# A change to a kernel

A Trainium2 kernel in Tile for eight cores. Each change is traced through the code before it is run; then its result is given, and at the end why.

## The inputs

From the reference program:

~~~python
kernel_name = 'mk_seq_preln_d1_jaxref_r4_f49497'
_drawn_inputs = setup_float32
def setup_float32(seed: int=0):
    np.random.seed(seed)
    _w = jnp.asarray
    def _L0_attn_setup():
        import jax, jax.numpy as jnp
        import numpy as np
        D_MODEL = 512
        GN_EPS = 1e-05
        key = jax.random.key(0)
        ks = jax.random.split(key, 6)
        B, T, D = (4, 512, D_MODEL)
        s = 1.0 / np.sqrt(D)
        return {'x': jax.random.normal(ks[0], (B, T, D), dtype=jnp.float32), 'Wr': jax.random.normal(ks[1], (D, D), dtype=jnp.float32) * s, 'Wk': jax.random.normal(ks[2], (D, D), dtype=jnp.float32) * s, 'Wv': jax.random.normal(ks[3], (D, D), dtype=jnp.float32) * s, 'Wo': jax.random.normal(ks[4], (D, D), dtype=jnp.float32) * s, 'decay': jnp.ones((D,), dtype=jnp.float32) * 0.99, 'gn_weight': jnp.ones((D,), dtype=jnp.float32), 'gn_bias': jnp.zeros((D,), dtype=jnp.float32)}
    _L0_attn_in = _L0_attn_setup()
    def _L0_ffn_setup():
        import jax, jax.numpy as jnp
        import numpy as np
        E = 64
        K = 4
        H = 512
        I = 384
        C = 64
        B, S = (1, 512)
        key = jax.random.key(0)
        ks = jax.random.split(key, 8)
        sh = 1.0 / np.sqrt(H).astype(np.float32)
        si = 1.0 / np.sqrt(I).astype(np.float32)
        return {'x': jax.random.normal(ks[0], (B, S, H), jnp.float32), 'w_router': jax.random.normal(ks[1], (E, H), jnp.float32) * sh, 'w_gate': jax.random.normal(ks[2], (E, H, I), jnp.float32) * sh, 'w_up': jax.random.normal(ks[3], (E, H, I), jnp.float32) * sh, 'w_down': jax.random.normal(ks[4], (E, I, H), jnp.float32) * si, 'w_sh_gate': jax.random.normal(ks[5], (H, I), jnp.float32) * sh, 'w_sh_up': jax.random.normal(ks[6], (H, I), jnp.float32) * sh, 'w_sh_down': jax.random.normal(ks[7], (I, H), jnp.float32) * si}
    _L0_ffn_in = _L0_ffn_setup()
    _d = {'L0_attn_x': _L0_attn_in['x'], 'L0_attn_Wr': _L0_attn_in['Wr'], 'L0_attn_Wk': _L0_attn_in['Wk'], 'L0_attn_Wv': _L0_attn_in['Wv'], 'L0_attn_Wo': _L0_attn_in['Wo'], 'L0_attn_decay': _L0_attn_in['decay'], 'L0_attn_gn_weight': _L0_attn_in['gn_weight'], 'L0_attn_gn_bias': _L0_attn_in['gn_bias'], 'L0_ffn_w_router': _L0_ffn_in['w_router'], 'L0_ffn_w_gate': _L0_ffn_in['w_gate'], 'L0_ffn_w_up': _L0_ffn_in['w_up'], 'L0_ffn_w_down': _L0_ffn_in['w_down'], 'L0_ffn_w_sh_gate': _L0_ffn_in['w_sh_gate'], 'L0_ffn_w_sh_up': _L0_ffn_in['w_sh_up'], 'L0_ffn_w_sh_down': _L0_ffn_in['w_sh_down']}
    _x0 = _d['L0_attn_x']
    _d['L0_attn_x'] = jax.random.normal(jax.random.fold_in(jax.random.key(0), 1), (2, 1024, 512), dtype=_x0.dtype)
    del _x0
    return _d
def setup_float32(seed=0):
    import zlib
    import numpy as np
    out = dict(_drawn_inputs(seed))
    spreads = {'L0_attn_decay': (0.9900000095367432, 0.2),
     'L0_attn_gn_weight': (1.0, 0.2),
     'L0_attn_gn_bias': (0.0, 0.1)}
    factors = {}
    for name, (base, spread) in spreads.items():
        noise = np.random.default_rng([zlib.crc32(name.encode()), seed]).standard_normal(out[name].shape)
        drawn = base * np.exp(spread * noise) if base else spread * noise
        out[name] = jnp.asarray(drawn.astype(out[name].dtype))
    for name, factor in factors.items():
        out[name] = (out[name] * factor).astype(out[name].dtype)
    return out
def setup_inputs():
    return {k: jnp.asarray(v).astype(jnp.bfloat16) for k, v in setup_float32(0).items()}
~~~

## The kernel

This version passes the check below.

~~~python
import math
import ml_dtypes
import numpy as np
import concourse.bass as bass
from concourse import mybir
F32 = mybir.dt.float32
BF = mybir.dt.bfloat16
FP16 = mybir.dt.float16
I16 = mybir.dt.int16
U32 = mybir.dt.uint32
A = mybir.AluOpType
ACTF = mybir.ActivationFunctionType
AX = mybir.AxisListType
GROUPS = [list(range(8))]
MESH = ("core_a", "core_b", "hbm")
LN_1E10 = math.log(1e10)
def input_shard_spec():
    return {
        "L0_attn_x": (None, MESH, None),
        "L0_ffn_w_gate": (MESH, None, None),
        "L0_ffn_w_up": (MESH, None, None),
        "L0_ffn_w_down": (MESH, None, None),
    }
def _tables():
    p = np.arange(128)
    ident = np.eye(128, dtype=np.float32)
    tri = -(p[:, None] > p[None, :]).astype(np.float32) - 4096.0 * ident
    ones = np.ones((128, 128), np.float32)
    rm = np.ones((128, 8, 16), np.float32)
    rm[:, :, 0] = 0
    dm = np.zeros((128, 8, 8), np.float32)
    for s in range(128):
        dm[s, :, s % 8] = 1
    base = np.zeros((2, 8, 8), np.float32)
    for r in range(8):
        for e in range(8):
            base[:, r, e] = (e // 2) * 1024 + r * 128 + (e % 2) * 64
    base = np.tile(base.reshape(1, 128), (128, 1))
    io1 = np.tile(np.arange(1, 129, dtype=np.float32)[None], (128, 1))
    tab = np.concatenate([tri, ones, rm.reshape(128, 128), base, dm.reshape(128, 64)], 1)
    idt = np.concatenate([ident, io1], 1)
    pid = np.zeros((8, 128, 20), np.float32)
    for s in range(8):
        pid[s, :, 0] = s * 128 - 1
        for r in range(8):
            if r < s:
                pid[s, :, 4 + r] = 128 * (s - 1 - r)
                pid[s, :, 12 + r] = 1.0
    sel = np.zeros((4, 128, 128), np.float32)
    for q in range(4):
        for a in range(16):
            for e in range(8):
                sel[q, a * 8 + e, (e % 2) * 64 + 4 * a + q] = 1
    row = np.zeros((128, 8, 16), np.float32)
    for t in range(16):
        row[:, :, t] = (t * 128 + p)[:, None]
    h16 = np.concatenate([sel.transpose(1, 0, 2).reshape(128, 512), row.reshape(128, 128)], 1)
    return idt.astype(ml_dtypes.bfloat16), tab.astype(ml_dtypes.bfloat16), pid, h16.astype(np.float16)
def kernel(tc, ins, outs):
    nc = tc.nc
    V, S, G, T, D = nc.vector, nc.scalar, nc.gpsimd, nc.tensor, nc.sync
    out = outs[0]
    x = ins["L0_attn_x"]
    id_np, tab_np, pid_np, h16_np = _tables()
    id_d = nc.inline_tensor(id_np)
    tab_d = nc.inline_tensor(tab_np)
    pid_d = nc.inline_tensor(pid_np)
    h16_d = nc.inline_tensor(h16_np)
    with (
        tc.tile_pool(name="c", bufs=1) as cp,
        tc.tile_pool(name="w", bufs=2) as wp,
        tc.tile_pool(name="ps", bufs=6, space=bass.MemoryType.PSUM) as pp,
        tc.tile_pool(name="pa", bufs=1, space=bass.MemoryType.PSUM) as pa,
        tc.tile_pool(name="dr", bufs=1, space=bass.MemoryType.DRAM) as dp,
        tc.manual_schedule(),
    ):
        cnt = [0]
        def ps(shape, dt=F32):
            cnt[0] += 1
            return pp.tile(shape, dt, tag="ps", name=f"ps{cnt[0]}")
        def sb(shape, dt, name, tag=None):
            return cp.tile(shape, dt, name=name, tag=tag or name)
        def tmp(shape, dt, name):
            cnt[0] += 1
            return wp.tile(shape, dt, name=f"{name}{cnt[0]}", tag=name)
        def after(dma, inst):
            tc.add_manual_dep(
                dma.ins,
                inst.ins.name,
                mybir.DependencyInfo(mybir.DependencyClass.Sync, mybir.DependencyReason.DATA),
                reason="pace weight loads",
            )
        rec_c = sb([128, 8, 8], F32, "rec_c")
        rec_s = sb([128, 8, 4], F32, "rec_s")
        Wr = sb([128, 8, 16], BF, "Wr")
        rq = sb([128, 8, 16], BF, "rq")
        xall = dp.tile([2048, 512], BF, name="xall")
        yall = dp.tile([4100, 512], BF, name="yall")
        xs = sb([128, 2, 512], BF, "xs")
        idt = sb([128, 256], BF, "idt")
        decr = sb([4, 128], BF, "decr")
        gvr = sb([8, 128], BF, "gvr")
        wrt_raw = sb([64, 512], BF, "wrt_raw")
        tab = sb([128, 576], BF, "tab")
        h16 = sb([128, 640], FP16, "h16")
        raw = sb([128, 4, 4, 512], BF, "raw", tag="big16")
        W = {}
        D.dma_start(out=xs[:, 0, :], in_=x[0])
        S.dma_start(out=decr[:], in_=ins["L0_attn_decay"].rearrange("(c p) -> c p", p=128))
        S.dma_start(out=idt[:], in_=id_d[:, :])
        D.dma_start(out=xs[:, 1, :], in_=x[1])
        for i, n in enumerate(("Wk", "Wv", "Wr", "Wo")):
            W[n] = raw[:, i]
            D.dma_start(out=W[n], in_=ins["L0_attn_" + n].rearrange("(c p) d -> p c d", p=128))
        D.dma_start(out=wrt_raw[:], in_=ins["L0_ffn_w_router"][:, :])
        D.dma_start(out=tab[:], in_=tab_d[:, :])
        ident, io1 = idt[:, 0:128], idt[:, 128:256]
        tri, ones, rmask = tab[:, 0:128], tab[:, 128:256], tab[:, 256:384]
        base, dmask = tab[:, 384:512], tab[:, 512:576]
        sel, myrow = h16[:, 0:512], h16[:, 512:640]
        shg = sb([128, 4, 384], BF, "shg")
        shu = sb([128, 4, 384], BF, "shu")
        shd = sb([128, 3, 512], BF, "shd")
        wg = [sb([128, 4, 384], BF, f"wg{e}") for e in range(8)]
        wu = [sb([128, 4, 384], BF, f"wu{e}") for e in range(8)]
        wd = [sb([128, 3, 512], BF, f"wd{e}") for e in range(8)]
        pend = []
        for e in range(8):
            pend.append((wg[e], ins["L0_ffn_w_gate"][e].rearrange("(p c) i -> p c i", c=4)))
            pend.append((wu[e], ins["L0_ffn_w_up"][e].rearrange("(p c) i -> p c i", c=4)))
            pend.append((wd[e], ins["L0_ffn_w_down"][e].rearrange("(c p) h -> p c h", p=128)))
        pend.insert(6, (shg, ins["L0_ffn_w_sh_gate"].rearrange("(c p) i -> p c i", p=128)))
        pend.insert(7, (shu, ins["L0_ffn_w_sh_up"].rearrange("(c p) i -> p c i", p=128)))
        pend.insert(8, (shd, ins["L0_ffn_w_sh_down"].rearrange("(c p) h -> p c h", p=128)))
        pend.insert(9, (h16, h16_d[:, :]))
        def load_experts(n, inst=None):
            for k in range(n):
                if not pend:
                    return
                dst, src = pend.pop(0)
                d = D.dma_start(out=dst[:], in_=src)
                if inst is not None and k == 0:
                    after(d, inst)
        zt = sb([128, 512], BF, "zt")
        V.memset(zt[:], 0.0)
        acc = [pa.tile([128, 512], F32, name=f"acc{b}") for b in range(2)]
        def warm(n, cols=512):
            for _ in range(n):
                T.matmul(acc[1][:, 0:cols], lhsT=zt[:, 0:128], rhs=zt[:, 0:cols], start=True, stop=True)
        eps = sb([128, 2], F32, "eps")
        G.memset(eps[:], -0.5)
        pid = G.partition_id()
        pt = sb([128, 20], F32, "pt")
        G.dma_start(out=pt[:], in_=pid_d[bass.ds(pid, 1), :, :].rearrange("o p f -> (o p) f"))
        for i, n in enumerate(("gn_weight", "gn_bias")):
            G.dma_start(out=gvr[4 * i : 4 * i + 4, :], in_=ins["L0_attn_" + n].rearrange("(c p) -> c p", p=128))
        S.preload_act_table_set("natural_log_exp_and_others")
        warm(8)
        cc = tc.collective(
            replica_groups=GROUPS,
            shared_outs=[rec_c[:], rec_s[:], Wr[:], rq[:], xall[0:1024], xall[1024:2048]],
            sems=6,
        )
        with cc as c1:
            xn = sb([128, 2, 512], BF, "xn")
            mv1 = sb([128, 2, 2], F32, "mv1")
            rs1 = sb([128, 2], F32, "rs1")
            dp_ = ps([128, 4], BF)
            T.transpose(dp_[:], decr[:], ident[0:4, 0:4])
            warm(2)
            dec = sb([128, 4], F32, "dec")
            st0 = tmp([128, 6], F32, "bn")
            st1 = tmp([128, 6], F32, "bn")
            V.bn_stats(st0[:], xs[:, 0, :])
            V.tensor_scalar(dec[:], dp_[:], -1.0, 80.0, A.mult, A.min)
            S.activation(out=dec[:], in_=dec[:], func=ACTF.Exp)
            V.bn_stats(st1[:], xs[:, 1, :])
            V.bn_aggr(mv1[:, 0, :], st0[:])
            V.bn_aggr(mv1[:, 1, :], st1[:])
            V.tensor_scalar(dec[:], dec[:], 1.0, None, A.add)
            V.tensor_scalar(rs1[:], mv1[:, :, 1], 1e-5, None, A.add)
            G.tensor_tensor(rs1[:], rs1[:], eps[:], A.pow)
            V.reciprocal(dec[:], dec[:])
            V.tensor_scalar(dec[:], dec[:], 1e-7, None, A.max)
            logd = sb([128, 4], F32, "logd")
            S.activation(out=logd[:], in_=dec[:], func=ACTF.Ln)
            for b in range(2):
                V.tensor_scalar(
                    xn[:, b, :], xs[:, b, :], mv1[:, b, 0:1], rs1[:, b : b + 1], A.subtract, A.mult
                )
            WT = {n: sb([128, 4, 512], BF, "T" + n) for n in ("Wk", "Wv", "Wr", "Wo")}
            def wtrans(n, h):
                t = ps([128, 2, 512], BF)
                for dc in range(2):
                    for ec in range(4):
                        d0 = (2 * h + dc) * 128
                        T.transpose(t[:, dc, ec * 128 : (ec + 1) * 128], W[n][:, ec, d0 : d0 + 128], ident)
                return WT[n][:, 2 * h : 2 * h + 2, :], t[:]
            w0 = wtrans("Wk", 0)
            w1 = wtrans("Wk", 1)
            S.copy(*w0)
            V.tensor_copy(*w1)
            xnT = sb([128, 4, 256], BF, "xnT")
            t = ps([128, 4, 256], BF)
            for c in range(4):
                for b in range(2):
                    T.transpose(t[:, c, b * 128 : (b + 1) * 128], xn[:, b, c * 128 : (c + 1) * 128], ident)
            V.tensor_copy(xnT[:], t[:])
            Dt = sb([128, 4, 128], F32, "Dt")
            Gt = sb([128, 4, 128], F32, "Gt")
            cG = sb([128, 4], F32, "cG")
            coef = sb([128, 8, 4], F32, "coef")
            G.tensor_tensor(
                Dt[:], io1.unsqueeze(1).to_broadcast([128, 4, 128]),
                logd[:].unsqueeze(2).to_broadcast([128, 4, 128]), A.mult,
            )
            G.tensor_tensor(
                coef[:], pt[:, 4:12].unsqueeze(2).to_broadcast([128, 8, 4]),
                logd[:].unsqueeze(1).to_broadcast([128, 8, 4]), A.mult,
            )
            V.tensor_scalar(cG[:], logd[:], pt[:, 0:1], LN_1E10, A.mult, A.add)
            S.activation(out=cG[:], in_=cG[:], func=ACTF.Exp)
            S.activation(out=Dt[:], in_=Dt[:], func=ACTF.Exp)
            S.activation(out=coef[:], in_=coef[:], func=ACTF.Exp)
            for c in range(4):
                G.tensor_scalar(Gt[:, c, :], Dt[:, c, :], cG[:, c : c + 1], 1.0, A.mult, A.min)
            w0 = wtrans("Wv", 0)
            w1 = wtrans("Wv", 1)
            S.copy(*w0)
            V.tensor_copy(*w1)
            warm(2)
            S.preload_act_table_set("sigmoid_and_others")
            load_experts(7)
            gvp = ps([128, 8], BF)
            T.transpose(gvp[:], gvr[:], ident[0:8, 0:8])
            vecf = sb([128, 2, 4], F32, "vecf")
            V.tensor_copy(vecf[:].rearrange("p i c -> p (i c)"), gvp[:])
            Sl = sb([128, 4, 2, 128], F32, "Sl")
            def kv_mm(c):
                kp = ps([128, 2, 256])
                for i, n in ((1, "Wv"), (0, "Wk")):
                    for dc in range(4):
                        T.matmul(
                            kp[:, i, :], lhsT=WT[n][:, dc, c * 128 : (c + 1) * 128], rhs=xnT[:, dc, :],
                            start=(dc == 0), stop=(dc == 3),
                        )
                return kp
            def kv_rest(c, kp):
                gb = Gt[:, c, :].unsqueeze(1).to_broadcast([128, 2, 128])
                kv = tmp([128, 2, 128], F32, "kv")
                vg = tmp([128, 2, 128], F32, "vg")
                if c == 0:
                    V.tensor_tensor(vg[:], kp[:, 1, :].rearrange("p (b t) -> p b t", b=2), gb, A.mult)
                else:
                    vs = tmp([128, 2, 128], F32, "vs")
                    S.copy(vs[:].rearrange("p b t -> p (b t)"), kp[:, 1, :])
                    G.tensor_tensor(vg[:], vs[:], gb, A.mult)
                V.tensor_tensor(kv[:], vg[:], kp[:, 0, :].rearrange("p (b t) -> p b t", b=2), A.mult)
                for b in range(2):
                    last = V.tensor_tensor_scan(
                        Sl[:, c, b, :], dec[:, c : c + 1].to_broadcast([128, 128]), kv[:, b, :], 0.0, A.mult, A.add
                    )
                return last
            R = sb([128, 4, 2, 128], F32, "R")
            rS = sb([128, 4, 2, 128], F32, "rS")
            rD = sb([128, 4, 2, 128], F32, "rD")
            def r_mm(c):
                rp = ps([128, 256])
                for dc in range(4):
                    T.matmul(
                        rp[:], lhsT=WT["Wr"][:, dc, c * 128 : (c + 1) * 128], rhs=xnT[:, dc, :],
                        start=(dc == 0), stop=(dc == 3),
                    )
                return S.activation(
                    out=R[:, c, :, :].rearrange("p b t -> p (b t)"), in_=rp[:], func=ACTF.Sigmoid
                )
            k0 = kv_mm(0)
            k1 = kv_mm(1)
            kv_rest(0, k0)
            kv_rest(1, k1)
            w0 = wtrans("Wr", 0)
            S.copy(*w0)
            k2 = kv_mm(2)
            kv_rest(2, k2)
            w1 = wtrans("Wr", 1)
            S.copy(*w1)
            k3 = kv_mm(3)
            kv_rest(3, k3)
            snd_c = sb([128, 8], F32, "snd_c")
            snd_i = V.tensor_copy(snd_c[:].rearrange("p (c b) -> p c b", b=2), Sl[:, :, :, 127])
            G.tensor_tensor(coef[:], coef[:], pt[:, 12:20].unsqueeze(2).to_broadcast([128, 8, 4]), A.mult)
            for c in range(4):
                r_last = r_mm(c)
            load_experts(5, snd_i)
            inc = c1.remote_dma_broadcast_einops(
                rec_c[:], snd_c[:], remote_sem=c1.sems[0], repeat="R p f -> S p R f"
            )
            c1.wait_inc(c1.sems[0], inc, acquire=[rec_c[:]])
            for c in range(4):
                V.tensor_tensor(rS[:, c], R[:, c], Sl[:, c], A.mult)
            for c in range(4):
                (G if c < 2 else V).tensor_tensor(
                    rD[:, c], R[:, c], Dt[:, c, :].unsqueeze(1).to_broadcast([128, 2, 128]), A.mult
                )
            gbb = sb([128, 4, 128], BF, "gbb")
            G.tensor_copy(gbb[:], vecf[:, 1, :].unsqueeze(2).to_broadcast([128, 4, 128]))
            onesf = sb([128, 128], F32, "onesf")
            G.memset(onesf[:], 1.0 / (1024 * 512))
            w0 = wtrans("Wo", 0)
            w1 = wtrans("Wo", 1)
            S.copy(*w0)
            S.copy(*w1)
            WTs = sb([128, 4, 512], BF, "WTs")
            for c in range(2):
                G.tensor_scalar(WTs[:, c, :], WT["Wo"][:, c, :], vecf[:, 0, c : c + 1], None, A.mult)
            wrT = sb([128, 4, 64], F32, "wrT")
            wrTb = sb([128, 4, 64], BF, "wrTb")
            twr = ps([128, 4, 64], BF)
            for c in range(4):
                T.transpose(twr[:, c, :], wrt_raw[:, c * 128 : (c + 1) * 128], ident[0:64, 0:64])
            S.copy(wrTb[:], twr[:])
            warm(4)
            ce = sb([128, 8, 8], F32, "ce")
            V.tensor_tensor(
                ce[:].rearrange("p (c b) r -> p r c b", b=2),
                rec_c[:].rearrange("p r (c b) -> p r c b", b=2),
                coef[:].unsqueeze(3).to_broadcast([128, 8, 4, 2]),
                A.mult,
            )
            carry = sb([128, 8], F32, "carry")
            V.tensor_reduce(carry[:], ce[:], axis=AX.X, op=A.add)
            Ob = sb([128, 4, 2, 128], BF, "Ob")
            stat = sb([128, 2, 2, 4], F32, "stat")
            for b in range(2):
                for c in range(4):
                    V.scalar_tensor_tensor(
                        Ob[:, c, b, :], rD[:, c, b, :], carry[:, 2 * c + b : 2 * c + b + 1], rS[:, c, b, :],
                        A.mult, A.add, accum_out=stat[:, 0, b, c : c + 1],
                    )
                    jk = tmp([128, 128], BF, "jk")
                    S.activation(
                        out=jk[:], in_=Ob[:, c, b, :], func=ACTF.Square, accum_out=stat[:, 1, b, c : c + 1]
                    )
            for c in (2, 3):
                V.tensor_scalar(WTs[:, c, :], WT["Wo"][:, c, :], vecf[:, 0, c : c + 1], None, A.mult)
            vp = ps([128, 512])
            for c in range(4):
                T.matmul(vp[:], lhsT=gbb[:, c, :], rhs=WT["Wo"][:, c, :], start=(c == 0), stop=(c == 3))
            swp = ps([128, 64])
            for c in range(4):
                T.matmul(swp[:], lhsT=ones, rhs=wrTb[:, c, :], start=(c == 0), stop=(c == 3))
            warm(4)
            t = ps([128, 16])
            T.matmul(t[:], lhsT=onesf[:], rhs=stat[:].rearrange("p s b c -> p (s b c)"), start=True, stop=True)
            snd_s = sb([128, 4], F32, "snd_s")
            snd_i = V.tensor_reduce(snd_s[:], t[:].rearrange("p (k c) -> p k c", c=4), axis=AX.X, op=A.add)
            inc = c1.remote_dma_broadcast_einops(
                rec_s[:], snd_s[:], remote_sem=c1.sems[1], repeat="R p f -> S p R f"
            )
            c1.wait_inc(c1.sems[1], inc, acquire=[rec_s[:]])
            load_experts(10, snd_i)
            S.preload_act_table_set("exp_and_others")
            U = sb([128, 512], F32, "U")
            up = ps([128, 512])
            for c in range(4):
                T.matmul(up[:], lhsT=ones, rhs=WTs[:, c, :], start=(c == 0), stop=(c == 3))
            S.copy(U[:], up[:])
            zp = []
            for b in range(2):
                z = ps([128, 512])
                for c in range(4):
                    T.matmul(z[:], lhsT=Ob[:, c, b, :], rhs=WTs[:, c, :], start=(c == 0), stop=(c == 3))
                zp.append(z)
            xv = sb([128, 2, 512], F32, "xv")
            for b in range(2):
                V.tensor_tensor(xv[:, b, :], xs[:, b, :], vp[:], A.add)
            S.copy(wrT[:], twr[:])
            sw = sb([128, 64], F32, "sw")
            S.copy(sw[:], swp[:])
            identf = sb([128, 128], F32, "identf")
            G.tensor_copy(identf[:], ident)
            warm(4)
            mm = sb([128, 4], F32, "mm")
            V.tensor_reduce(mm[:], rec_s[:].rearrange("p r k -> p k r"), axis=AX.X, op=A.add)
            nmean = sb([128, 2], F32, "nmean")
            V.tensor_scalar(nmean[:], mm[:, 0:2], -1.0, None, A.mult)
            gr = sb([128, 2], F32, "gr")
            V.tensor_tensor(gr[:], mm[:, 0:2], nmean[:], A.mult)
            V.tensor_tensor(gr[:], mm[:, 2:4], gr[:], A.add)
            V.tensor_scalar(gr[:], gr[:], 0.0, 1e-5, A.max, A.add)
            G.tensor_tensor(gr[:], gr[:], eps[:], A.pow)
            x1 = sb([128, 2, 512], F32, "x1")
            xh = sb([128, 2, 512], BF, "xh")
            xt = sb([128, 2, 512], F32, "xt", tag="rS")
            x1T = sb([128, 2, 4, 128], F32, "x1T", tag="Sl")
            sx = sb([128, 2], F32, "sx")
            nm2 = sb([128, 2], F32, "nm2")
            v2 = sb([128, 2], F32, "v2")
            rs2 = sb([128, 2], F32, "rs2")
            nmr = sb([128, 2], F32, "nmr")
            Wsel = sb([128, 8, 2, 8], BF, "Wsel")
            jk2 = sb([128, 512], BF, "jk2")
            lp, lg, mx, nmx, we, mk, w4, sm = ({} for _ in range(8))
            def x1_(b):
                V.scalar_tensor_tensor(
                    x1[:, b, :], xt[:, b, :], gr[:, b : b + 1], xv[:, b, :], A.mult, A.add,
                    accum_out=sx[:, b : b + 1],
                )
                V.tensor_scalar(nm2[:, b : b + 1], sx[:, b : b + 1], -1.0 / 512, None, A.mult)
            def x1t(b):
                t = ps([128, 4, 128])
                for c in range(4):
                    T.transpose(t[:, c, :], x1[:, b, c * 128 : (c + 1) * 128], identf[:])
                return t
            def logits(b):
                lp[b] = ps([128, 64])
                for c in range(4):
                    T.matmul(lp[b][:], lhsT=x1T[:, b, c, :], rhs=wrT[:, c, :], start=(c == 0), stop=(c == 3))
            def var2(b):
                S.activation(
                    out=jk2[:], in_=x1[:, b, :], func=ACTF.Square, bias=nm2[:, b : b + 1],
                    accum_out=v2[:, b : b + 1],
                )
                G.tensor_scalar(v2[:, b : b + 1], v2[:, b : b + 1], 1.0 / 512, 1e-5, A.mult, A.add)
                G.tensor_tensor(rs2[:, b : b + 1], v2[:, b : b + 1], eps[:, 0:1], A.pow)
                G.tensor_tensor(nmr[:, b : b + 1], nm2[:, b : b + 1], rs2[:, b : b + 1], A.mult)
            def norm2(b):
                S.activation(
                    out=xh[:, b, :], in_=x1[:, b, :], func=ACTF.Identity, bias=nmr[:, b : b + 1],
                    scale=rs2[:, b : b + 1],
                )
            def route1(b):
                lg[b] = tmp([128, 64], F32, "lg")
                V.scalar_tensor_tensor(lg[b][:], sw[:], nm2[:, b : b + 1], lp[b][:], A.mult, A.add)
                mx[b] = tmp([128, 8], F32, "mx")
                V.max(mx[b][:], lg[b][:])
            def route2(b):
                nmx[b] = tmp([128, 1], F32, "nmx")
                V.scalar_tensor_tensor(nmx[b][:], mx[b][:, 0:1], -1.0, rs2[:, b : b + 1], A.mult, A.mult)
                we[b] = tmp([128, 64], F32, "we")
                S.activation(out=we[b][:], in_=lg[b][:], func=ACTF.Exp, bias=nmx[b][:], scale=rs2[:, b : b + 1])
                mk[b] = tmp([128, 64], F32, "mk")
                V.tensor_scalar(mk[b][:], lg[b][:], mx[b][:, 3:4], -1.0, A.is_ge, A.add)
            def route3(b):
                w4[b] = tmp([128, 64], F32, "w4")
                sm[b] = tmp([128, 1], F32, "sm")
                V.scalar_tensor_tensor(w4[b][:], mk[b][:], 1.0, we[b][:], A.add, A.mult, accum_out=sm[b][:])
                V.reciprocal(sm[b][:], sm[b][:])
                return V.scalar_tensor_tensor(
                    Wsel[:, :, b, :], w4[b][:].rearrange("p (s e) -> p s e", e=8), sm[b][:],
                    mk[b][:].rearrange("p (s e) -> p s e", e=8), A.mult, A.add,
                )
            V.scalar_tensor_tensor(xt[:, 0, :], U[:], nmean[:, 0:1], zp[0][:], A.mult, A.add)
            x1_(0)
            t0 = x1t(0)
            S.copy(x1T[:, 0], t0[:])
            V.scalar_tensor_tensor(xt[:, 1, :], U[:], nmean[:, 1:2], zp[1][:], A.mult, A.add)
            x1_(1)
            warm(2)
            logits(0)
            t1 = x1t(1)
            warm(3)
            var2(0)
            var2(1)
            route1(0)
            V.tensor_copy(x1T[:, 1], t1[:])
            route2(0)
            logits(1)
            warm(6)
            norm2(0)
            route3(0)
            route1(1)
            route2(1)
            norm2(1)
            ws_i = route3(1)
            atab = sb([128, 16, 128], I16, "atab", tag="rD")
            qtab = sb([128, 4, 128], I16, "qtab")
            for a in range(16):
                G.memset(atab[:, a, :], 4 * a)
            for a in range(4):
                G.memset(qtab[:, a, :], a)
            inc = c1.remote_dma_broadcast_einops(
                Wr[:], Wsel[:].rearrange("p s b e -> p s (b e)"), remote_sem=c1.sems[3],
                rearrange="R p S f -> S p R f",
            )
            c1.wait_inc(c1.sems[3], inc, acquire=[Wr[:]])
            inc = c1.remote_dma_broadcast_einops(
                xall[0:1024], xh[:, 0, :], remote_sem=c1.sems[2], repeat="R p f -> S (R p) f"
            )
            c1.wait_inc(c1.sems[2], inc, acquire=[xall[0:1024]])
            inc = c1.remote_dma_broadcast_einops(
                xall[1024:2048], xh[:, 1, :], remote_sem=c1.sems[4], repeat="R p f -> S (R p) f"
            )
            c1.wait_inc(c1.sems[4], inc, acquire=[xall[1024:2048]])
            load_experts(2, ws_i)
            S.preload_act_table_set("silu_and_others")
            xhT = sb([128, 4, 256], BF, "xhT", tag="xnT")
            t = ps([128, 4, 256], BF)
            for b in range(2):
                for c in range(4):
                    T.transpose(t[:, c, b * 128 : (b + 1) * 128], xh[:, b, c * 128 : (c + 1) * 128], ident)
            S.copy(xhT[:], t[:])
            act = sb([128, 3, 256], BF, "act", tag="gbb")
            def shared_gu(ic):
                gp = ps([128, 2, 256])
                for i, w in enumerate((shg, shu)):
                    for c in range(4):
                        T.matmul(
                            gp[:, i, :], lhsT=w[:, c, ic * 128 : (ic + 1) * 128], rhs=xhT[:, c, :],
                            start=(c == 0), stop=(c == 3),
                        )
                return gp
            def shared_act(ic, gp):
                sg = tmp([128, 256], F32, "sg")
                S.activation(out=sg[:], in_=gp[:, 0, :], func=ACTF.Silu)
                V.tensor_tensor(act[:, ic, :], sg[:], gp[:, 1, :], A.mult)
            Wv3 = Wr[:].rearrange("p r (b e) -> p e b r", e=8)
            m = sb([128, 128], BF, "m")
            m4 = m[:].rearrange("p (e b r) -> p e b r", b=2, r=8)
            for b in range(2):
                V.tensor_scalar(m4[:, :, b], Wv3[:, :, b], 0.0, None, A.is_ge)
            Wet = sb([128, 128], FP16, "Wet")
            w4v = Wet[:].rearrange("p (e b r) -> p e b r", b=2, r=8)
            for b in range(2):
                S.copy(w4v[:, :, b], Wv3[:, :, b])
            cum = sb([128, 128], BF, "cum")
            V.tensor_tensor_scan(cum[:], rmask, m[:], 0.0, A.mult, A.add)
            pos = ps([128, 128])
            T.matmul(pos[:], lhsT=tri, rhs=m[:], start=True, stop=False)
            T.matmul(pos[:], lhsT=ones, rhs=cum[:], start=False, stop=True)
            q = sb([128, 128], I16, "q")
            V.tensor_scalar(q[:], pos[:], 4095.0, None, A.add)
            lo = sb([128, 128], I16, "lo")
            V.tensor_scalar(lo[:], q[:], 3, None, A.bitwise_and)
            hi = sb([128, 128], I16, "hi")
            V.tensor_scalar(hi[:], q[:], 0x7FFC, None, A.bitwise_and)
            oe = sb([128, 4, 128], FP16, "oe")
            V.tensor_tensor(oe[:], lo[:].unsqueeze(1).to_broadcast([128, 4, 128]), qtab[:], A.is_equal)
            oa = sb([128, 16, 8, 16], FP16, "oa", tag="R")
            ob = sb([128, 2, 4, 8, 16], FP16, "ob", tag="Ob")
            V.tensor_tensor(
                ob[:, 0].rearrange("p q e t -> p q (e t)"), oe[:],
                myrow.unsqueeze(1).to_broadcast([128, 4, 128]), A.mult,
            )
            V.tensor_tensor(
                ob[:, 1].rearrange("p q e t -> p q (e t)"), oe[:],
                Wet[:].unsqueeze(1).to_broadcast([128, 4, 128]), A.mult,
            )
            for b in range(2):
                t8 = slice(8 * b, 8 * b + 8)
                V.tensor_tensor(
                    oa[:, :, :, t8],
                    hi[:].rearrange("p (e t) -> p e t", t=16)[:, :, t8].unsqueeze(1).to_broadcast([128, 16, 8, 8]),
                    atab[:].rearrange("p a (e t) -> p a e t", t=16)[:, :, :, t8], A.is_equal,
                )
            qs = sb([128, 8, 2, 8], BF, "qs")
            for b in range(2):
                G.tensor_scalar(
                    qs[:, :, b, :], q[:].rearrange("p (e b r) -> p b r e", b=2, r=8)[:, b], 64.0, None, A.min
                )
            inc = c1.remote_dma_broadcast_einops(
                rq[:], qs[:].rearrange("p s b e -> p s (b e)"), remote_sem=c1.sems[5],
                rearrange="R p S f -> S p R f",
            )
            c1.wait_inc(c1.sems[5], inc, acquire=[rq[:]])
        gp0 = shared_gu(0)
        gp1 = shared_gu(1)
        ip = ps([128, 64])
        oav = oa[:].rearrange("p a e t -> p t (a e)")
        obv = ob[:].rearrange("p v q e t -> p t (v q e)")
        for tt in range(16):
            T.matmul(ip[:], lhsT=oav[:, tt], rhs=obv[:, tt], start=(tt == 0), stop=(tt == 15))
        idm = sb([128, 2, 4, 4, 2], FP16, "idm")
        V.tensor_tensor(idm[:].rearrange("p v q j r -> p (v q j r)"), ip[:], dmask, A.mult)
        twp = ps([128, 2, 4])
        for qq in range(4):
            for par in range(2):
                T.matmul(
                    twp[:], lhsT=sel[:, qq * 128 : (qq + 1) * 128], rhs=idm[:, :, qq, :, par],
                    start=(qq == 0 and par == 0), stop=(qq == 3 and par == 1),
                )
        idx = sb([128, 4], U32, "idx")
        V.tensor_copy(idx[:], twp[:, 0, :])
        wsl = sb([128, 4], F32, "wsl")
        V.tensor_copy(wsl[:], twp[:, 1, :])
        xg = []
        xg4 = sb([128, 4, 512], BF, "xg4", tag="TWr")
        for j in range(4):
            g = xg4[:, j]
            g_last = G.indirect_dma_start(
                out=g, out_offset=None, in_=xall[:],
                in_offset=bass.IndirectOffsetOnAxis(ap=idx[:, j : j + 1], axis=0),
            )
            xg.append(g)
            load_experts((1, 1, 0, 27)[j], g_last)
        gp2 = shared_gu(2)
        shared_act(0, gp0)
        shared_act(1, gp1)
        zero = sb([4, 512], BF, "zero")
        G.memset(zero[:], 0.0)
        D.dma_start(out=yall[4096:4100], in_=zero[:])
        inv = sb([128, 128], F32, "inv")
        key = sb([128, 2, 8, 8], F32, "key")
        rqv = rq[:].rearrange("p r (b e) -> p b r e", b=2)
        iv = inv[:].rearrange("p (b r e) -> p b r e", b=2, r=8)
        bv = base.rearrange("p (b r e) -> p b r e", b=2, r=8)
        row8 = sb([128, 2, 8], F32, "row8")
        rowi = sb([128, 2, 8], U32, "rowi")
        for b in range(2):
            V.tensor_tensor(key[:, b], rqv[:, b], bv[:, b], A.add)
            V.tensor_scalar(iv[:, b], rqv[:, b], 64.0, 8192.0, A.is_ge, A.mult)
            V.scalar_tensor_tensor(iv[:, b], iv[:, b], -1.0, key[:, b], A.mult, A.subtract)
            V.max(row8[:, b, :], iv[:, b].rearrange("p r e -> p (r e)"))
        V.tensor_scalar(rowi[:], row8[:], -1.0, 4096.0, A.mult, A.min)
        allo = sb([128, 2, 8, 512], BF, "allo", tag="big16")
        c2 = tc.collective(
            replica_groups=GROUPS,
            shared_outs=[yall[j * 1024 : (j + 1) * 1024] for j in range(4)] + [allo[:, 0], allo[:, 1]],
            sems=6, stream="late",
        )
        with c2 as c2:
            xT = {}
            gus = {}
            def ffn_T(j):
                t = ps([128, 4, 128], BF)
                xgv = xg[j].rearrange("p (h c) -> p c h", c=4)
                for hc in range(4):
                    T.transpose(t[:, hc, :], xgv[:, hc, :], ident)
                xT[j] = sb([128, 4, 128], BF, f"xT{j}")
                V.tensor_copy(xT[j][:], t[:])
            def ffn_gu(j):
                gp = ps([128, 2, 3, 64])
                up2 = ps([128, 2, 3, 64])
                for k in range(2):
                    e = 2 * j + k
                    for dst, w in ((gp, wg[e]), (up2, wu[e])):
                        for ic in range(3):
                            for hc in range(4):
                                T.matmul(
                                    dst[:, k, ic, :], lhsT=w[:, hc, ic * 128 : (ic + 1) * 128],
                                    rhs=xT[j][:, hc, k * 64 : (k + 1) * 64], start=(hc == 0), stop=(hc == 3),
                                )
                return gp, up2
            def ffn_act(j, gu2):
                gp, up2 = gu2
                sg = tmp([128, 2, 3, 64], F32, "esg")
                S.activation(out=sg[:], in_=gp[:], func=ACTF.Silu)
                gus[j] = tmp([128, 2, 3, 64], BF, "gu")
                V.tensor_tensor(gus[j][:], sg[:], up2[:], A.mult)
            def ffn_d(j):
                yp = ps([128, 512])
                for ic in range(3):
                    for k in range(2):
                        T.matmul(
                            yp[k * 64 : (k + 1) * 64, :], lhsT=gus[j][:, k, ic, :], rhs=wd[2 * j + k][:, ic, :],
                            start=(ic == 0), stop=(ic == 2),
                        )
                return yp
            def ffn_y(j, yp):
                y = tmp([128, 512], BF, "y")
                S.activation(out=y[:], in_=yp[:], func=ACTF.Copy, scale=wsl[:, j : j + 1])
                dst = yall[j * 1024 : (j + 1) * 1024]
                inc = c2.remote_dma_broadcast_einops(
                    dst, y[:], remote_sem=c2.sems[j], repeat="R p f -> S (R p) f"
                )
                c2.wait_inc(c2.sems[j], inc, acquire=[dst])
            ffn_T(0)
            g0 = ffn_gu(0)
            ffn_T(1)
            ffn_act(0, g0)
            ffn_T(2)
            yp = ffn_d(0)
            ffn_y(0, yp)
            shared_act(2, gp2)
            g1 = ffn_gu(1)
            ffn_T(3)
            ffn_act(1, g1)
            g2 = ffn_gu(2)
            yp = ffn_d(1)
            ffn_act(2, g2)
            ffn_y(1, yp)
            g3 = ffn_gu(3)
            yp = ffn_d(2)
            ffn_act(3, g3)
            ffn_y(2, yp)
            yp = ffn_d(3)
            ffn_y(3, yp)
            for b in range(2):
                t = acc[b]
                for ic in range(3):
                    T.matmul(
                        t[:], lhsT=act[:, ic, b * 128 : (b + 1) * 128], rhs=shd[:, ic, :], start=(ic == 0), stop=False
                    )
            def cgather(b, cg, k):
                G.indirect_dma_start(
                    out=cg[:, k], out_offset=None, in_=yall[:],
                    in_offset=bass.IndirectOffsetOnAxis(ap=rowi[:, b, k : k + 1], axis=0),
                )
                T.matmul(acc[b][:], lhsT=ident, rhs=cg[:, k], start=False, stop=(k == 3))
            def finish(b):
                fin = sb([128, 512], BF, f"fin{b}")
                V.tensor_tensor(fin[:], x1[:, b, :], acc[b][:], A.add)
                inc = c2.remote_dma_broadcast_einops(
                    allo[:, b], fin[:], remote_sem=c2.sems[4 + b], repeat="R p f -> S p R f"
                )
                c2.wait_inc(c2.sems[4 + b], inc, acquire=[allo[:, b]])
            cg = [sb([128, 4, 512], BF, f"cg{b}", tag=("TWk", "TWv")[b]) for b in range(2)]
            for k in range(4):
                cgather(0, cg[0], k)
            for k in range(3):
                cgather(1, cg[1], k)
            finish(0)
            cgather(1, cg[1], 3)
            finish(1)
        for b in range(2):
            D.dma_start(out=out[b].rearrange("(r p) f -> p r f", p=128), in_=allo[:, b])
~~~

## The check

Each version is built for the chip and then run in the instruction-level simulator with its race detector on. The run must end, and the outputs must be finite and agree with the reference within bounds. A version can fail by a data race, a semaphore race, a deadlock, NaN or inf, wrong values, a read of memory that it has not written, or a refusal by the build. The simulator fills memory that was never written with NaN and refuses most reads of bytes that still belong to an earlier tile. Tile gives a tile its slot at its first write; tiles of one tag take their slots in the order in which the code first writes them, while other ready work may be reordered; a deadlock over slots is found when the kernel is built.

## Change 1, to the kernel above

~~~diff
--- before.py
+++ after.py
@@ -3,6 +3,7 @@
 import numpy as np
 import concourse.bass as bass
 from concourse import mybir
+from concourse.replica_groups import get_cc_xor_peer_info
 F32 = mybir.dt.float32
 BF = mybir.dt.bfloat16
 FP16 = mybir.dt.float16
@@ -358,7 +359,7 @@
                 rec_s[:], snd_s[:], remote_sem=c1.sems[1], repeat="R p f -> S p R f"
             )
             c1.wait_inc(c1.sems[1], inc, acquire=[rec_s[:]])
-            load_experts(10, snd_i)
+            load_experts(9, snd_i)
             S.preload_act_table_set("exp_and_others")
             U = sb([128, 512], F32, "U")
             up = ps([128, 512])
@@ -592,7 +593,7 @@
                 in_offset=bass.IndirectOffsetOnAxis(ap=idx[:, j : j + 1], axis=0),
             )
             xg.append(g)
-            load_experts((1, 1, 0, 27)[j], g_last)
+            load_experts((2, 1, 0, 27)[j], g_last)
         gp2 = shared_gu(2)
         shared_act(0, gp0)
         shared_act(1, gp1)
@@ -697,20 +698,34 @@
                     in_offset=bass.IndirectOffsetOnAxis(ap=rowi[:, b, k : k + 1], axis=0),
                 )
                 T.matmul(acc[b][:], lhsT=ident, rhs=cg[:, k], start=False, stop=(k == 3))
+            fin = []
             def finish(b):
-                fin = sb([128, 512], BF, f"fin{b}")
-                V.tensor_tensor(fin[:], x1[:, b, :], acc[b][:], A.add)
-                inc = c2.remote_dma_broadcast_einops(
-                    allo[:, b], fin[:], remote_sem=c2.sems[4 + b], repeat="R p f -> S p R f"
-                )
-                c2.wait_inc(c2.sems[4 + b], inc, acquire=[allo[:, b]])
+                f = sb([128, 512], BF, f"fin{b}")
+                V.tensor_tensor(f[:], x1[:, b, :], acc[b][:], A.add)
+                fin.append(f)
             cg = [sb([128, 4, 512], BF, f"cg{b}", tag=("TWk", "TWv")[b]) for b in range(2)]
             for k in range(4):
                 cgather(0, cg[0], k)
-            for k in range(3):
+            finish(0)
+            for k in range(4):
                 cgather(1, cg[1], k)
-            finish(0)
-            cgather(1, cg[1], 3)
             finish(1)
-        for b in range(2):
-            D.dma_start(out=out[b].rearrange("(r p) f -> p r f", p=128), in_=allo[:, b])
+            for arm in tc.SwitchCoreId([mybir.EngineType.Pool, mybir.EngineType.SP]):
+                rank = arm.logical % 8
+                if rank == 0:
+                    total = sum(
+                        get_cc_xor_peer_info(arm.logical + r, r, node_id_4=arm.node_id_4).peer_dma_mask.bit_count()
+                        for r in range(1, 8)
+                    )
+                    for b in range(2):
+                        c2.wait_inc(c2.sems[4 + b], total, acquire=[allo[:, b]])
+                    for b in range(2):
+                        D.dma_start(out=out[b, 0:128], in_=fin[b][:])
+                        D.dma_start(out=out[b, 128:].rearrange("(r p) f -> p r f", p=128), in_=allo[:, b, 1:])
+                    continue
+                to = get_cc_xor_peer_info(arm.logical, rank, node_id_4=arm.node_id_4)
+                for b in range(2):
+                    c2.remote_dma(
+                        allo[:, b, rank, :], fin[b][:], remote_sem=c2.sems[4 + b],
+                        pid=to.peer_pid, routing_id=to.peer_routing_id, dma_engine_mask=to.peer_dma_mask,
+                    )
~~~

### Trace

1. Hunks in order.
   - Import: adds `get_cc_xor_peer_info`, a build-time helper.
   - `load_experts(10, snd_i)` becomes 9. It touches the list `pend` and the weight tiles.
   - `(1, 1, 0, 27)[j]` becomes `(2, 1, 0, 27)[j]`, touching the same list.
   - `finish(b)` now only computes `fin{b}` from `x1` and `acc[b]` and appends it to the list `fin`. Two broadcasts into `allo` and two waits on `c2.sems[4]` and `c2.sems[5]` go.
   - The gather order becomes four for b=0, `finish(0)`, four for b=1, `finish(1)`.
   - The two final output DMAs on every core go. A `SwitchCoreId` over Pool and SP replaces them. Rank 0 waits and writes `out`; ranks 1 to 7 send `fin` into `allo[:, b, rank, :]` of a peer.

2. Weight loads: does any tile miss its load, or is it read first?
   - `pend` holds 24 expert entries plus four inserts, 28 in all.
   - The old pops were 7, 5, 10, 2, then 1, 1, 0, and the remaining 2. The new pops are 7, 5, 9, 2 (23), then 2 (25), 1 (26), 0, and the remaining 2 through the 27. All 28 are still popped.
   - The first twelve pops include `shg`, `shu`, `shd` at 6 to 8 and `h16` at 9, so `myrow` and `sel` keep their writer.
   - Entry 25 is now issued at j=0 after `g_last`. Every load still precedes `ffn_gu` and `ffn_d` in code, so Tile records the write before the read. `after` takes effect only for k == 0, and its target `g_last` comes earlier in the code. There is no cycle here.

3. The new `finish` and the name `fin`.
   - `fin = []` is defined before `finish` is called, and the tile is local `f` with names `fin0` and `fin1`. Each keeps its own tag in the bufs=1 pool, as before, so no space is added.
   - `V.tensor_tensor(f[:], x1[:, b, :], acc[b][:], A.add)` has one PSUM input and one SBUF input, writing bf16 to SBUF. That is legal for the Vector engine.

4. PSUM order around the moved `finish(0)`. Could Vector read `acc[0]` while TensorE writes its bank?
   - `acc[0]` and `acc[1]` are [128, 512] fp32, one 2 KiB bank each, so the b=1 matmuls go to another bank. The Trainium skill's PSUM page makes the bank and quadrant the unit of collision.
   - The read of `acc[0]` follows the `k == 3` matmul with `stop=True` in code, a plain tile dependency.
   - `acc[1]` was last used by `warm`, and its group restarts with `start=(ic == 0)`. Accumulation is unaffected.

5. Rank 0's receive count. Does `total` equal what arrives?
   - On that arm `arm.logical` is a multiple of 8. For r=1, the info is asked of core `logical + 1` with xor 1, giving `logical`; r=4 gives `logical + 4` to `logical`; r=7 likewise.
   - A sender on rank 4 calls `get_cc_xor_peer_info(arm.logical, rank)`, the same arguments: its own id and xor 4. The mask it passes as `dma_engine_mask` is therefore the one whose bits the receiver counted.
   - Each sender issues one DMA per b, on `sems[4 + b]`, so each semaphore receives the sum of seven masks. One wait takes that whole sum, so no partial set of increments can satisfy it.
   - This rests on one increment per masked engine. The DMA page describes each participating engine posting its own +1, but for remote DMA the Trainium skill does not say; `remote_dma`'s body is not printed.

6. Are other increments mixed into `sems[4]` and `sems[5]`? `ffn_y` uses `c2.sems[j]` for j 0 to 3. The old uses of 4 and 5 are deleted from `finish`. Ranks 1 to 7 receive nothing on these two, and their arms hold no `wait_inc`. Every sender reaches its arm after `finish(1)`, with no dependence on rank 0's late waits. There is no circular wait.

7. Bytes written and read in `allo`.
   - The senders fill r = 1 to 7 of each half. Slot `allo[:, b, 0, :]` is written by nobody.
   - Rank 0 reads `allo[:, b, 1:]`, shape [128, 7, 512], and `out[b, 128:]` has 896 rows, which `(r p)` with p=128 splits as 7 by 128. The shapes agree, and the unwritten slot is not read.
   - Rows 0 to 127 come from `fin[b]`, [128, 512], which is rank 0's own token block. The row order matches the old gather, where r was the sending rank.

8. May a remote write land in `allo` while its `big16` slot still holds `raw`? `c2`'s `shared_outs` still names `allo[:, 0]` and `allo[:, 1]`, so the collective keeps the announcement that the passing version's broadcasts relied on. `raw`'s last readers are the `wtrans("Wo", ...)` transposes, well before `c2` opens. Rank 0's reads come after `wait_inc(..., acquire=[allo[:, b]])`, which ties the DMAs to the arrivals.

9. Cross-engine order in the switch. The arm runs on Pool and SP, and Vector writes `fin` before it. `fin[b][:]` is a tile operand in both the SP output DMA and `remote_dma`, so Tile supplies the wait. The two output DMAs of one b write disjoint rows. All are issued within the listed engines, provided `remote_dma` and `wait_inc` are on Pool, as is likely; the line deciding their engine is not printed.

10. `out` on ranks 1 to 7: who writes it now? Nobody; `continue` ends only rank 0's arm, and the other arms send only. Whether every core's copy of `out` is compared, or only the first, is not in the printed lines. `input_shard_spec` covers inputs only. If all copies were compared, unwritten output would be NaN. The careful rank 0 split shows a gather to a single core, not an accidental loss, but no printed line settles it.

11. Weighing. Loads, PSUM order, counts, shapes and the skipped slot all close on printed lines. The riskiest new access is rank 0's read of `allo[:, b, 1:]`, closed by `c2.wait_inc(c2.sems[4 + b], total, acquire=[allo[:, b]])` with matching masks. What remains open is the unwritten `out` on seven cores (NaN if compared) and, less likely, a builder refusal of collective calls inside switch arms. The forecast is a pass, with those reservations.

Verdict before the run: it passes the check (chance of passing: 64 in 100).

### Result

The version passed the check.

## Why change 1 passed

A near version read memory that it had not written, or went out of bounds:

~~~text
concourse.bass_interp.WorkerFailure: Worker process crashed during simulation: 2 (exit code 1), 3 (exit code 1), 4 (exit code 1), 5 (exit code 1), 6 (exit code 1), 7 (exit code 1), 8 (exit code 1)
Worker 2 raised RuntimeError: Attempt to read data for sbuf tensor allo_830 (id: 156) accessed memory that's potentially conflicting with
- raw_127 (line 83, id: 17)
(The other workers' errors are in this exception's `raised`, and on stderr.)
~~~

From that version to this one:

~~~diff
--- before.py
+++ after.py
@@ -711,5 +711,5 @@
                 cgather(1, cg[1], k)
             finish(1)
-            for arm in tc.SwitchCoreId([mybir.EngineType.Pool]):
+            for arm in tc.SwitchCoreId([mybir.EngineType.Pool, mybir.EngineType.SP]):
                 rank = arm.logical % 8
                 if rank == 0:
@@ -720,4 +720,7 @@
                     for b in range(2):
                         c2.wait_inc(c2.sems[4 + b], total, acquire=[allo[:, b]])
+                    for b in range(2):
+                        D.dma_start(out=out[b, 0:128], in_=fin[b][:])
+                        D.dma_start(out=out[b, 128:].rearrange("(r p) f -> p r f", p=128), in_=allo[:, b, 1:])
                     continue
                 to = get_cc_xor_peer_info(arm.logical, rank, node_id_4=arm.node_id_4)
@@ -727,5 +730,2 @@
                         pid=to.peer_pid, routing_id=to.peer_routing_id, dma_engine_mask=to.peer_dma_mask,
                     )
-        for b in range(2):
-            D.dma_start(out=out[b, 0:128], in_=fin[b][:])
-            D.dma_start(out=out[b, 128:].rearrange("(r p) f -> p r f", p=128), in_=allo[:, b, 1:])
~~~

Only rank 0 announces a count on `c2.sems[4 + b]`, and only its `allo` receives the peers' pushes. The code could most easily break at a read of `allo` on a core where nothing arrives. The version holds because both reads, `in_=allo[:, b, 1:]`, stand inside the `rank == 0` arm, after `c2.wait_inc(c2.sems[4 + b], total, acquire=[allo[:, b]])`. `wait_inc` itself holds no engine: it makes this core's later reads of `allo[:, b]` wait for `total`, and a dependent inside an arm waits for that arm's count. The D queue can carry those DMAs there because the switch lists `mybir.EngineType.SP`. Slot 0, which nobody pushes, is skipped and replaced by `fin[b][:]`.

In the near version the switch lists Pool only and the output DMAs stand after the join, so every core runs them. Workers 2 to 8, likely ranks 1 to 7, read an `allo` that nothing had written on their core. Its `big16` bytes still belonged to `raw`, as the message says: `allo_830` conflicting with `raw_127`. The first worker, likely rank 0, is absent from the list. The deciding rule, that most reads of bytes still owned by an earlier tile are refused, a DMA's read of `allo` here among them, comes from the check's text and the message.

On a chip. No chip run of this version is shown, and a pass in the simulator leaves that open.

The trace in hindsight. Steps 7 and 10 decided it: the only read of `allo` is rank 0's, over slots 1 to 7. False: step 2, "Entry 25 is now issued at j=0 after `g_last`": entry 25 was popped at j=0 before the change too; the entry that moved there is 24, and as k == 0 it alone gets the edge from `g_last`. Step 2's count of 28 pops is right. Step 9, "provided `remote_dma` and `wait_inc` are on Pool, as is likely": by default `wait_inc` executes nothing on any engine. Steps 5 and 9 rested on unprinted `remote_dma` lines. Step 8 saw the `raw` overlap but closed it by the last readers and the `shared_outs`, not by which cores read. The pass settles the count in step 5, the unwritten `out` of step 10 and the builder doubt of step 11.

To carry over. When a broadcast is replaced by a gather to one core, check that every read of the receive buffer stands in the arm of the core that receives, and that slots nobody sends are not read.
